# A change to a kernel

A Trainium2 kernel in raw Bass. Each change is traced through the code before it is run; then its result is given, and at the end why.

## The inputs

From the reference program:

~~~python
kernel_name = 'mk_dlrm_tower_d1_rec_r8_3a6445'
~~~

The reference program's inputs, by name, type and shape:

~~~text
dense_ctx: float32 [512, 16]
ids: int32 [512, 39]
tbl_0: float32 [1250, 16]
tbl_1: float32 [1250, 16]
tbl_2: float32 [12500, 16]
tbl_3: float32 [1250, 16]
tbl_4: float32 [125000, 16]
tbl_5: float32 [1250, 16]
tbl_6: float32 [1250, 16]
tbl_7: float32 [12500, 16]
tbl_8: float32 [125000, 16]
tbl_9: float32 [1250, 16]
tbl_10: float32 [125000, 16]
tbl_11: float32 [1000, 16]
tbl_12: float32 [1000, 16]
tbl_13: float32 [125000, 16]
tbl_14: float32 [1000, 16]
tbl_15: float32 [125000, 16]
tbl_16: float32 [1250, 16]
tbl_17: float32 [1250, 16]
tbl_18: float32 [1250, 16]
tbl_19: float32 [125000, 16]
tbl_20: float32 [1250, 16]
tbl_21: float32 [1250, 16]
tbl_22: float32 [12500, 16]
tbl_23: float32 [12500, 16]
tbl_24: float32 [12500, 16]
tbl_25: float32 [12500, 16]
tbl_26: float32 [125000, 16]
tbl_27: float32 [125000, 16]
tbl_28: float32 [1000, 16]
tbl_29: float32 [1000, 16]
tbl_30: float32 [1250, 16]
tbl_31: float32 [125000, 16]
tbl_32: float32 [125000, 16]
tbl_33: float32 [12500, 16]
tbl_34: float32 [1250, 16]
tbl_35: float32 [125000, 16]
tbl_36: float32 [1000, 16]
tbl_37: float32 [12500, 16]
tbl_38: float32 [1250, 16]
W_top1: float32 [272, 512]
b_top1: float32 [512]
W_top2: float32 [512, 256]
b_top2: float32 [256]
W_top3: float32 [256, 1]
L0_rec_W1: float32 [128, 39, 39]
L0_rec_b1: float32 [128]
L0_rec_W2: float32 [128, 128, 39]
L0_rec_b2: float32 [128]
~~~

## The kernel

This version passes the check below.

~~~python
import concourse.bass as bass
from concourse import mybir
from contextlib import ExitStack
TABLES = 39
def build_tower(nc, dense_t, ids_t, field_base, table, w1_fwd, w1_rev, b1, w2_t, b2, w_top1, b_top1, w_top2,
                b_top2, w_top3, y_out):
    F32, F32R, I32 = mybir.dt.float32, mybir.dt.float32r, mybir.dt.int32
    ALU = mybir.AluOpType
    ACT = mybir.ActivationFunctionType
    AXES = mybir.AxisListType.XY
    P = 128
    FIELDS = TABLES
    D = table.shape[1]
    S = b1.shape[0]
    BATCH = y_out.shape[0]
    TILES = 4
    NS = TILES * P
    SB = NS // D
    TD = D // TILES
    STEPS = BATCH // SB
    LEAD = 3
    GF = P // SB
    GATHERS = -(-FIELDS // GF)
    g_rows = [min(P, (FIELDS - GF * j) * SB) for j in range(GATHERS)]
    SHIFTS = (FIELDS + 1) // 2
    PAIRS = FIELDS * SHIFTS
    KS = P // FIELDS
    KR = KS * FIELDS
    KT = -(-SHIFTS // KS)
    k_rows = [min(KR, PAIRS - KR * t) for t in range(KT)]
    WIDE = FIELDS + SHIFTS - 1
    STORES = sum((n >= GF) + (n % GF > 0) for n in (FIELDS, WIDE - FIELDS))
    STEP_X0 = FIELDS * TILES
    GM = 4
    KINDS = "AVAVAAVAAV"
    NG = len(KINDS)
    groups = [(g, min(GM, FIELDS - GM * g)) for g in range(NG)]
    V_GROUPS = [x for x in groups if KINDS[x[0]] == "V"]
    A_GROUPS = [x for x in groups if KINDS[x[0]] == "A"]
    NV, NA = len(V_GROUPS), len(A_GROUPS)
    V_OPS = sum(n for _, n in V_GROUPS)
    ADDS = NA - 2
    V_RING, A_RING = 2, 4
    assert (TILES * NV) % V_RING == 0 and (TILES * NA) % A_RING == 0
    assert KINDS[-1] == "V" and GM * NG >= FIELDS and all(n == GM for _, n in A_GROUPS)
    T_AT = 22
    X0_AT = T_AT + 2
    P2_AT = 14
    P2T_AT = P2_AT + 2
    L1_AT = [11, 14, 18, 21, 25, 28, 32]
    PAIRS_AT = [at - 4 for at in L1_AT]
    RELU_AT = L1_AT[-1] + 1
    LO_AT = RELU_AT + 2
    P1_AT = 3
    GATHER_FROM = 1
    FINISH_AT = [(2, 1), (2, 2), (2, 3), (3, 0), (3, 1)]
    MLP_AT = [17, 20, 23, 26, 29, 33, 36]
    RELUS_AT = [at + 2 for at in MLP_AT]
    HID1, HID2 = w_top1.shape[1], w_top2.shape[1]
    C1, C2 = HID1 // P, HID2 // P
    DENSE = dense_t.shape[0]
    assert len(MLP_AT) == C1 + C2 + 1 and C1 == A_RING and C2 == 2
    NF = BATCH - SB
    FRONT, LAST = slice(0, NF), slice(NF, BATCH)
    ctx = ExitStack()
    with ctx:
        def sb(name, shape, dt=F32):
            return ctx.enter_context(nc.sbuf_tensor(name, shape, dt))
        def pb(name, shape):
            return ctx.enter_context(nc.psum_tensor(name, shape, F32))
        def sem(name):
            return ctx.enter_context(nc.semaphore(name))
        ids_in_sb = sb("ids_in_sb", [P, STEPS * GATHERS], I32)
        base_sb = sb("base_sb", [P, STEPS * GATHERS], I32)
        ids_sb = sb("ids_sb", [P, STEPS * GATHERS], I32)
        ids_step = sb("ids_step", [P, GATHERS], I32)
        rows_first = sb("rows_first", [P, GATHERS * D])
        rows_second = sb("rows_second", [P, GATHERS * D])
        scratch = nc.dram_tensor("x0_scratch", (STEPS, WIDE, NS), F32, kind="Internal").ap()
        x0 = sb("x0", [P, STEPS * STEP_X0])
        near = sb("near", [KR, NS])
        far = sb("far", [KR, KT, NS])
        pairs = sb("pairs", [KR, KT, NS])
        ident = sb("ident", [P, P])
        ones = sb("ones", [P, P])
        sel_low = sb("sel_low", [P, SB])
        sel = sb("sel", [P, SB])
        w1f = sb("w1f", [KR, KT, S])
        w1r = sb("w1r", [KR, KT, S])
        w1s = sb("w1s", [KR, KT, S])
        w2 = sb("w2", [S, FIELDS * S])
        w2_hi = sb("w2_hi", [S, FIELDS * S], F32R)
        w2_lo = sb("w2_lo", [S, FIELDS * S], F32R)
        b1c = sb("b1c", [S, 1])
        b2r = sb("b2r", [P, S])
        x1 = sb("x1", [S, NS])
        x1_hi = sb("x1_hi", [S, NS], F32R)
        x1_lo = sb("x1_lo", [S, NS], F32R)
        prod = sb("prod", [P, NA, GM * S])
        psum_g = sb("psum_g", [P, 2, GM * S])
        acc = sb("acc", [P, 2, 2 * S])
        fold = sb("fold", [P, GM * S])
        total = sb("total", [P, S])
        p2 = sb("p2", [P, 2, S])
        p1_t = sb("p1_t", [S, BATCH])
        p2_t = sb("p2_t", [S, BATCH])
        dense = sb("dense", [DENSE, BATCH])
        wt1 = sb("wt1", [P, 2, HID1])
        wt1_dense = sb("wt1_dense", [DENSE, HID1])
        wt2 = sb("wt2", [P, C1, HID2])
        wt3 = sb("wt3", [P, C2])
        bt1 = sb("bt1", [P, C1])
        bt2 = sb("bt2", [P, C2])
        hid1 = sb("hid1", [P, C1, BATCH])
        hid2 = sb("hid2", [P, C2, BATCH])
        y_sb = sb("y_sb", [1, BATCH])
        yv = [pb(f"yv{i}", [P, GM * S]) for i in range(V_RING)]
        ya = [pb(f"ya{i}", [P, GM * S]) for i in range(A_RING)]
        side_ps = pb("side_ps", [P, NS])
        x0_ps = side_ps[:, 0:TILES * KR]
        p2_ps = side_ps[:, NS - SB:NS]
        x1_ps = pb("x1_ps", [P, NS])
        ids_in = sem("ids_in")
        w1_in = sem("w1_in")
        w2_in = sem("w2_in")
        bias_in = sem("bias_in")
        mlp_in = sem("mlp_in")
        ones_set = sem("ones_set")
        ident_set = sem("ident_set")
        ids_based = sem("ids_based")
        ids_staged = sem("ids_staged")
        rows_in = sem("rows_in")
        w1_fold = sem("w1_fold")
        w2_hi_set = sem("w2_hi_set")
        w2_lo_set = sem("w2_lo_set")
        sel_low_set = sem("sel_low_set")
        sel_set = sem("sel_set")
        scratch_in = sem("scratch_in")
        factors_in = sem("factors_in")
        x0_full = sem("x0_full")
        x0_set = sem("x0_set")
        pairs_done = sem("pairs_done")
        l1_done = sem("l1_done")
        x1_done = sem("x1_done")
        hi_done = sem("hi_done")
        lo_done = sem("lo_done")
        p1_done = sem("p1_done")
        ya_full = sem("ya_full")
        yv_full = sem("yv_full")
        prod_done = sem("prod_done")
        added = sem("added")
        macs = sem("macs")
        fold_a = sem("fold_a")
        fold_b = sem("fold_b")
        fold_c = sem("fold_c")
        fold_d = sem("fold_d")
        p2_done = sem("p2_done")
        p2_full = sem("p2_full")
        p2_set = sem("p2_set")
        h1_full = sem("h1_full")
        h1_set = sem("h1_set")
        h1_last_a = sem("h1_last_a")
        h1_last_v = sem("h1_last_v")
        h2_full = sem("h2_full")
        h2_set = sem("h2_set")
        h2_last_a = sem("h2_last_a")
        h2_last_v = sem("h2_last_v")
        y_full = sem("y_full")
        y_set = sem("y_set")
        y_stored = sem("y_stored")
        def x0_scalar(i, q, m):
            return x0[:, bass.ds(i * STEP_X0 + (q * FIELDS + m), 1)]
        def w2_cols(w, g, n):
            return w[:, GM * g * S:(GM * g + n) * S]
        block = ctx.enter_context(nc.Block())
        @block.sync
        def _(sp):
            sp.dma_start(ids_in_sb[:], ids_t).then_inc(ids_in, 16)
            sp.dma_start(base_sb[:], field_base).then_inc(ids_in, 16)
            full = KR * (KT - 1)
            for dst, src in ((w1f, w1_fwd), (w1r, w1_rev)):
                sp.dma_start(dst[:, 0:KT - 1, :],
                             src[0:full, :].rearrange("(t p) s -> p t s", p=KR)).then_inc(w1_in, 16)
                sp.dma_start(dst[0:k_rows[-1], KT - 1, :], src[full:PAIRS, :]).then_inc(w1_in, 16)
            sp.dma_start(b1c[:], b1.rearrange("(s a) -> s a", a=1)).then_inc(bias_in, 16)
            sp.dma_start(b2r[:], b2.partition_broadcast(P)).then_inc(bias_in, 16)
            sp.dma_start(w2[:], w2_t).then_inc(w2_in, 16)
            def store_rows(i, rows):
                sp.wait_ge(rows_in, (i + 1) * (16 * GATHERS))
                base = i * (WIDE * NS)
                for at, n in ((0, FIELDS), (FIELDS, WIDE - FIELDS)):
                    whole, left = n // GF, n % GF
                    if whole:
                        to = bass.AP(scratch.tensor, base + at * NS, [[D, P], [P * D, whole], [1, D]])
                        sp.dma_start(to, rows[:, 0:whole * D].rearrange("p (j d) -> p j d", d=D)
                                     ).then_inc(scratch_in, 16)
                    if left:
                        to = bass.AP(scratch.tensor, base + (at + whole * GF) * NS, [[D, left * SB], [1, D]])
                        sp.dma_start(to, rows[0:left * SB, whole * D:(whole + 1) * D]).then_inc(scratch_in, 16)
            def spread_factors(i):
                sp.wait_ge(scratch_in, (i + 1) * (16 * STORES))
                if not (isinstance(i, int) and i == 0):
                    sp.wait_ge(l1_done, i)
                base = i * (WIDE * NS)
                for j in range(KS):
                    part = slice(j * FIELDS, (j + 1) * FIELDS)
                    n = len(range(j, SHIFTS, KS))
                    sp.dma_start(near[part, :], bass.AP(scratch.tensor, base, [[NS, FIELDS], [1, NS]])
                                 ).then_inc(factors_in, 16)
                    sp.dma_start(far[part, 0:n, :], bass.AP(scratch.tensor, base + j * NS,
                                                            [[NS, FIELDS], [KS * NS, n], [1, NS]])
                                 ).then_inc(factors_in, 16)
            store_rows(0, rows_first)
            spread_factors(0)
            sp.dma_start(dense[:], dense_t).then_inc(mlp_in, 16)
            sp.dma_start(wt1[:], w_top1[0:2 * P, :].rearrange("(k p) n -> p k n", p=P)).then_inc(mlp_in, 16)
            sp.dma_start(wt1_dense[:], w_top1[2 * P:2 * P + DENSE, :]).then_inc(mlp_in, 16)
            sp.dma_start(wt2[:], w_top2.rearrange("(k p) n -> p k n", p=P)).then_inc(mlp_in, 16)
            sp.dma_start(wt3[:], w_top3).then_inc(mlp_in, 16)
            sp.dma_start(bt1[:], b_top1).then_inc(mlp_in, 16)
            sp.dma_start(bt2[:], b_top2).then_inc(mlp_in, 16)
            store_rows(1, rows_second)
            spread_factors(1)
            store_rows(2, rows_first)
            with nc.sync.Fori(2, STEPS - 1) as i:
                spread_factors(i)
                store_rows(i + 1, rows_second)
            spread_factors(STEPS - 1)
            sp.wait_ge(y_set, 2)
            sp.dma_start(y_out.rearrange("b a -> a b"), y_sb[:]).then_inc(y_stored, 16)
            sp.wait_ge(y_stored, 16)
        @block.gpsimd
        def _(pool):
            def stage_ids(i):
                if isinstance(i, int) and i == 2:
                    pool.wait_ge(scratch_in, 16 * STORES)
                elif not (isinstance(i, int) and i <= 2):
                    pool.wait_ge(scratch_in, i * (16 * STORES))
                if isinstance(i, int) and i > 0:
                    pool.wait_ge(rows_in, i * (16 * GATHERS))
                nc.gpsimd.tensor_copy(ids_step[:], ids_sb[:, bass.ds(i * GATHERS, GATHERS)]).then_inc(ids_staged, 1)
            def gather(j, rows):
                n = g_rows[j]
                nc.gpsimd.indirect_dma_start(
                    out=rows[0:n, j * D:(j + 1) * D], out_offset=None, in_=table,
                    in_offset=bass.IndirectOffsetOnAxis(ap=ids_step[0:n, j:j + 1], axis=0)).then_inc(rows_in, 16)
            def step(i, ahead):
                for q in range(TILES):
                    tile = i * TILES + q
                    out = psum_g[:, q % 2, :]
                    for j in range(ADDS):
                        at = q * ADDS + j - GATHER_FROM
                        if ahead and at == 0:
                            stage_ids(i + LEAD)
                        pool.wait_ge(prod_done, tile * NA + (j + 2))
                        if j == 0:
                            if not (isinstance(i, int) and i == 0 and q < 2):
                                pool.wait_ge(fold_a, tile - 1)
                            before = prod[:, 0, :]
                        else:
                            pool.wait_ge(added, tile * ADDS + j)
                            before = out
                        if ahead and at == 0:
                            pool.wait_ge(ids_staged, i + (LEAD + 1))
                        nc.gpsimd.tensor_tensor(out, before, prod[:, j + 1, :], ALU.add).then_inc(added, 1)
                        slots = TILES * ADDS - GATHER_FROM
                        if ahead and at >= 0:
                            for k in range(at * GATHERS // slots, (at + 1) * GATHERS // slots):
                                gather(k, rows_second)
            pool.wait_ge(ids_in, 32)
            nc.gpsimd.tensor_tensor(ids_sb[:], ids_in_sb[:], base_sb[:], ALU.add).then_inc(ids_based, 1)
            pool.wait_ge(ids_based, 1)
            for i in range(LEAD):
                stage_ids(i)
                pool.wait_ge(ids_staged, i + 1)
                for k in range(GATHERS):
                    gather(k, rows_second if i == 1 else rows_first)
                if i == 0:
                    nc.gpsimd.memset(ones[:], 1.0).then_inc(ones_set, 1)
                    pool.wait_ge(ones_set, 1)
                    nc.gpsimd.affine_select(out=ident[:], in_=ones[:], compare_op=ALU.is_equal, fill=0.0, base=0,
                                            pattern=[[-1, P]], channel_multiplier=1).then_inc(ident_set, 1)
                    nc.gpsimd.affine_select(out=sel_low[:], in_=ones[:, 0:SB], compare_op=ALU.is_ge, fill=0.0,
                                            base=0, pattern=[[-TD, SB]], channel_multiplier=1).then_inc(sel_low_set, 1)
                    pool.wait_ge(sel_low_set, 1)
                    nc.gpsimd.affine_select(out=sel[:], in_=sel_low[:], compare_op=ALU.is_ge, fill=0.0,
                                            base=TD - 1, pattern=[[TD, SB]], channel_multiplier=-1).then_inc(sel_set, 1)
            step(0, True)
            with nc.gpsimd.Fori(1, STEPS - LEAD) as i:
                step(i, True)
            with nc.gpsimd.Fori(STEPS - LEAD, STEPS) as i:
                step(i, False)
        @block.tensor
        def _(pe):
            def transpose_x0(i):
                pe.wait_ge(factors_in, (i + 1) * (32 * KS))
                if not (isinstance(i, int) and i <= 1):
                    pe.wait_ge(p2_set, i - 1)
                for q in range(TILES):
                    last = nc.tensor.transpose(x0_ps[:, q * KR:(q + 1) * KR], near[:, q::TILES],
                                               ident[0:KR, 0:KR])
                last.then_inc(x0_full, 1)
            def sum_p2(i):
                pe.wait_ge(p2_done, (i + 1) * TILES)
                nc.tensor.matmul(p2_ps, p2[:, (TILES - 1) % 2, :], sel[:], start=True, stop=True).then_inc(p2_full, 1)
            def layer1(i, t):
                pe.wait_ge(pairs_done, i * KT + (t + 1))
                if t == 0 and not (isinstance(i, int) and i == 0):
                    pe.wait_ge(x1_done, i)
                n = k_rows[t]
                last = nc.tensor.matmul(x1_ps[:], w1s[0:n, t, :], pairs[0:n, t, :],
                                        start=(t == 0), stop=(t == KT - 1))
                if t == KT - 1:
                    last.then_inc(l1_done, 1)
            def layer2(i, q, g, n):
                tile = i * TILES + q
                static = isinstance(i, int)
                if KINDS[g] == "V":
                    k = V_GROUPS.index((g, n))
                    if not (static and tile * NV + k < V_RING):
                        back = k - V_RING
                        done = sum(m for _, m in V_GROUPS[:back % NV + 1]) + (back // NV) * V_OPS
                        pe.wait_ge(macs, tile * V_OPS + done)
                    bank, full = yv[(q * NV + k) % V_RING], yv_full
                else:
                    k = A_GROUPS.index((g, n))
                    if not (static and tile * NA + k < A_RING):
                        pe.wait_ge(prod_done, tile * NA + (k - A_RING + 1))
                    bank, full = ya[(q * NA + k) % A_RING], ya_full
                out = bank[:, 0:n * S]
                hi, lo = x1_hi[:, q * P:(q + 1) * P], x1_lo[:, q * P:(q + 1) * P]
                nc.tensor.matmul(out, hi, w2_cols(w2_hi, g, n), start=True, stop=False)
                nc.tensor.matmul(out, hi, w2_cols(w2_lo, g, n), start=False, stop=False)
                nc.tensor.matmul(out, lo, w2_cols(w2_hi, g, n), start=False, stop=True).then_inc(full, 1)
            def hidden1(out, c, rows_of, start, stop):
                for k, (w, x) in enumerate(rows_of):
                    last = nc.tensor.matmul(out, w[:, c * P:(c + 1) * P], x, start=start and k == 0,
                                            stop=stop and k == len(rows_of) - 1)
                return last
            def front_mlp(u):
                if u < C1:
                    if u == 0:
                        pe.wait_ge(mlp_in, 16 * 7)
                        pe.wait_ge(x1_done, STEPS)
                        pe.wait_ge(p1_done, STEPS - 1)
                        pe.wait_ge(p2_set, STEPS - 1)
                    else:
                        pe.wait_ge(h1_set, u)
                    hidden1(x1_ps[:, 0:NF], u, ((wt1[:, 0, :], p1_t[:, FRONT]), (wt1_dense, dense[:, FRONT]),
                                                (wt1[:, 1, :], p2_t[:, FRONT])), True, True).then_inc(h1_full, 1)
                elif u < C1 + C2:
                    c = u - C1
                    if c == 0:
                        pe.wait_ge(h1_set, C1)
                    else:
                        pe.wait_ge(h2_set, c)
                    for k in range(C1):
                        last = nc.tensor.matmul(x1_ps[:, 0:NF], wt2[:, k, c * P:(c + 1) * P],
                                                hid1[:, k, FRONT], start=(k == 0), stop=(k == C1 - 1))
                    last.then_inc(h2_full, 1)
                else:
                    pe.wait_ge(h2_set, C2)
                    for k in range(C2):
                        last = nc.tensor.matmul(x1_ps[0:1, 0:NF], wt3[:, k:k + 1], hid2[:, k, FRONT],
                                                start=(k == 0), stop=(k == C2 - 1))
                    last.then_inc(y_full, 1)
            def last_mlp():
                pe.wait_ge(p1_done, STEPS)
                for c in range(C1):
                    pe.wait_ge(prod_done, STEPS * TILES * NA - (A_RING - 1 - c))
                    hidden1(ya[c][:, 0:SB], c, ((wt1[:, 0, :], p1_t[:, LAST]), (wt1_dense, dense[:, LAST])),
                            True, False)
                sum_p2(STEPS - 1)
                pe.wait_ge(p2_set, STEPS)
                for c in range(C1):
                    hidden1(ya[c][:, 0:SB], c, ((wt1[:, 1, :], p2_t[:, LAST]),), False, True).then_inc(h1_full, 1)
                pe.wait_ge(y_set, 1)
                for k in range(C1):
                    if k % 2 == 0:
                        pe.wait_ge(h1_last_a, k // 2 + 1)
                    else:
                        pe.wait_ge(h1_last_v, k // 2 + 1)
                    for c in range(C2):
                        last = nc.tensor.matmul((x1_ps, yv[0])[c][:, 0:SB], wt2[:, k, c * P:(c + 1) * P],
                                                hid1[:, k, LAST], start=(k == 0), stop=(k == C1 - 1))
                        if k == C1 - 1:
                            last.then_inc(h2_full, 1)
                for k in range(C2):
                    if k % 2 == 0:
                        pe.wait_ge(h2_last_a, k // 2 + 1)
                    else:
                        pe.wait_ge(h2_last_v, k // 2 + 1)
                    last = nc.tensor.matmul(yv[1][0:1, 0:SB], wt3[:, k:k + 1], hid2[:, k, LAST],
                                            start=(k == 0), stop=(k == C2 - 1))
                last.then_inc(y_full, 1)
            def step(i, ahead):
                first = isinstance(i, int) and i == 0
                for q in range(TILES):
                    if q == 0:
                        pe.wait_ge(lo_done, i * 2 + 1)
                    if q == TILES - 1:
                        pe.wait_ge(lo_done, i * 2 + 2)
                    for g, n in groups:
                        layer2(i, q, g, n)
                        at = q * NG + g
                        if at == P2_AT and not first:
                            pe.wait_ge(x0_set, i + 1)
                            sum_p2(i - 1)
                        if ahead and at == T_AT:
                            transpose_x0(i + 1)
                        if ahead and at in L1_AT:
                            layer1(i + 1, L1_AT.index(at))
                        if not ahead and at in MLP_AT:
                            front_mlp(MLP_AT.index(at))
            pe.wait_ge(ident_set, 1)
            pe.wait_ge(sel_set, 1)
            transpose_x0(0)
            pe.wait_ge(w1_fold, 2)
            for t in range(KT):
                layer1(0, t)
            pe.wait_ge(w2_hi_set, 1)
            pe.wait_ge(w2_lo_set, 1)
            step(0, True)
            with nc.tensor.Fori(1, STEPS - 1) as i:
                step(i, True)
            step(STEPS - 1, False)
            last_mlp()
        @block.scalar
        def _(act):
            def copy_x0(i):
                act.wait_ge(x0_full, i + 1)
                nc.scalar.copy(x0[:, bass.ds(i * STEP_X0, STEP_X0)].rearrange("p (q m) -> p q m", q=TILES),
                               x0_ps.rearrange("p (q m) -> p q m", q=TILES)[:, :, 0:FIELDS]).then_inc(x0_set, 1)
            def copy_p2(i):
                act.wait_ge(p2_full, i + 1)
                nc.scalar.copy(p2_t[:, bass.ds(i * SB, SB)], p2_ps).then_inc(p2_set, 1)
            def relu_x1(i):
                act.wait_ge(l1_done, i + 1)
                if not (isinstance(i, int) and i == 0):
                    act.wait_ge(lo_done, i * 2)
                    act.wait_ge(p1_done, i)
                nc.scalar.activation(x1[:].rearrange("s (q k) -> s q k", q=TILES),
                                     x1_ps[:].rearrange("s (k q) -> s q k", q=TILES), ACT.Relu,
                                     bias=b1c[:, 0:1]).then_inc(x1_done, 1)
            def split_hi(i, part):
                cols = slice(0, NS - P) if part == 0 else slice(NS - P, NS)
                act.wait_ge(x1_done, i + 1)
                if not (isinstance(i, int) and i == 0):
                    act.wait_ge(yv_full, i * (TILES * NV) - (NV if part == 0 else 0))
                nc.scalar.copy(x1_hi[:, cols], x1[:, cols]).then_inc(hi_done, 1)
            def products(i, q, k):
                g, n = A_GROUPS[k]
                tile = i * TILES + q
                act.wait_ge(ya_full, tile * NA + (k + 1))
                if not (isinstance(i, int) and tile == 0):
                    if k <= ADDS:
                        act.wait_ge(added, (tile - 1) * ADDS + max(k, 1))
                    else:
                        act.wait_ge(fold_a, tile)
                bank = ya[(q * NA + k) % A_RING]
                for j in range(n):
                    last = nc.scalar.activation(prod[:, k, j * S:(j + 1) * S], bank[:, j * S:(j + 1) * S],
                                                ACT.Copy, scale=x0_scalar(i, q, GM * g + j))
                last.then_inc(prod_done, 1)
            def front_mlp(u):
                if u < C1:
                    act.wait_ge(h1_full, u + 1)
                    nc.scalar.activation(hid1[:, u, FRONT], x1_ps[:, 0:NF], ACT.Relu,
                                         bias=bt1[:, u:u + 1]).then_inc(h1_set, 1)
                elif u < C1 + C2:
                    c = u - C1
                    act.wait_ge(h2_full, c + 1)
                    nc.scalar.activation(hid2[:, c, FRONT], x1_ps[:, 0:NF], ACT.Relu,
                                         bias=bt2[:, c:c + 1]).then_inc(h2_set, 1)
                else:
                    act.wait_ge(y_full, 1)
                    nc.scalar.copy(y_sb[:, FRONT], x1_ps[0:1, 0:NF]).then_inc(y_set, 1)
            def last_mlp():
                copy_p2(STEPS - 1)
                for c in range(0, C1, 2):
                    act.wait_ge(h1_full, C1 + c + 1)
                    nc.scalar.activation(hid1[:, c, LAST], ya[c][:, 0:SB], ACT.Relu,
                                         bias=bt1[:, c:c + 1]).then_inc(h1_last_a, 1)
                for c in range(0, C2, 2):
                    act.wait_ge(h2_full, C2 + c + 1)
                    nc.scalar.activation(hid2[:, c, LAST], (x1_ps, yv[0])[c][:, 0:SB], ACT.Relu,
                                         bias=bt2[:, c:c + 1]).then_inc(h2_last_a, 1)
                act.wait_ge(y_full, 2)
                nc.scalar.copy(y_sb[:, LAST], yv[1][0:1, 0:SB]).then_inc(y_set, 1)
            def step(i, ahead):
                for q in range(TILES):
                    for g, n in groups:
                        if KINDS[g] == "A":
                            products(i, q, A_GROUPS.index((g, n)))
                        at = q * NG + g
                        if ahead and at == X0_AT:
                            copy_x0(i + 1)
                        if at == P2T_AT and not (isinstance(i, int) and i == 0):
                            copy_p2(i - 1)
                        if ahead and at == RELU_AT:
                            relu_x1(i + 1)
                            split_hi(i + 1, 0)
                        if not ahead and at in RELUS_AT:
                            front_mlp(RELUS_AT.index(at))
                if ahead:
                    split_hi(i + 1, 1)
            act.wait_ge(w2_in, 16)
            nc.scalar.copy(w2_hi[:], w2[:]).then_inc(w2_hi_set, 1)
            act.wait_ge(bias_in, 32)
            copy_x0(0)
            relu_x1(0)
            split_hi(0, 0)
            split_hi(0, 1)
            step(0, True)
            with nc.scalar.Fori(1, STEPS - 1) as i:
                step(i, True)
            step(STEPS - 1, False)
            last_mlp()
        @block.vector
        def _(dve):
            def multiply_pairs(i, t):
                if t == 0:
                    dve.wait_ge(factors_in, (i + 1) * (32 * KS))
                    if not (isinstance(i, int) and i == 0):
                        dve.wait_ge(l1_done, i)
                n = k_rows[t]
                nc.vector.tensor_tensor(pairs[0:n, t, :], near[0:n, :], far[0:n, t, :],
                                        ALU.mult).then_inc(pairs_done, 1)
            def split_lo(i, part):
                cols = slice(0, NS - P) if part == 0 else slice(NS - P, NS)
                dve.wait_ge(hi_done, i * 2 + (part + 1))
                nc.vector.tensor_tensor(x1_lo[:, cols], x1[:, cols], x1_hi[:, cols], ALU.subtract).then_inc(lo_done, 1)
            def sum_x1(i):
                dve.wait_ge(x1_done, i + 1)
                nc.vector.tensor_reduce(p1_t[:, bass.ds(i * SB, SB)], x1[:].rearrange("s (q b e) -> s b q e", q=TILES, e=TD),
                                        AXES, ALU.add).then_inc(p1_done, 1)
            def mac_group(i, q, k, first):
                g, n = V_GROUPS[k]
                tile = i * TILES + q
                dve.wait_ge(yv_full, tile * NV + (k + 1))
                bank = yv[(q * NV + k) % V_RING]
                for j in range(n):
                    op = sum(m for _, m in V_GROUPS[:k]) + j
                    half = acc[:, q % 2, (op % 2) * S:(op % 2 + 1) * S]
                    y = bank[:, j * S:(j + 1) * S]
                    x = x0_scalar(i, q, GM * g + j)
                    if op == 0:
                        nc.vector.scalar_tensor_tensor(out=half, in0=y, scalar=x, in1=b2r[:], op0=ALU.mult,
                                                       op1=ALU.add).then_inc(macs, 1)
                    elif op == 1:
                        nc.vector.tensor_scalar(half, y, x, None, ALU.mult).then_inc(macs, 1)
                    else:
                        dve.wait_ge(macs, tile * V_OPS + (op - 1))
                        nc.vector.scalar_tensor_tensor(out=half, in0=y, scalar=x, in1=half, op0=ALU.mult,
                                                       op1=ALU.add).then_inc(macs, 1)
                    if (k, j) in FINISH_AT and not (first and q == 0):
                        part = FINISH_AT.index((k, j))
                        if q > 0:
                            finish_tile(i, q - 1, part)
                        else:
                            finish_tile(i - 1, TILES - 1, part)
            def finish_tile(i, q, part):
                tile = i * TILES + q
                begun = isinstance(i, int) and tile == 0
                if part == 0:
                    dve.wait_ge(added, (tile + 1) * ADDS)
                    dve.wait_ge(prod_done, (tile + 1) * NA)
                    if not begun:
                        dve.wait_ge(fold_d, tile)
                    nc.vector.tensor_tensor(fold[:], psum_g[:, q % 2, :], prod[:, NA - 1, :], ALU.add).then_inc(fold_a, 1)
                if part == 1:
                    dve.wait_ge(fold_a, tile + 1)
                    nc.vector.tensor_tensor(fold[:, 0:2 * S], fold[:, 0:2 * S], fold[:, 2 * S:4 * S], ALU.add).then_inc(fold_b, 1)
                if part == 2:
                    dve.wait_ge(fold_b, tile + 1)
                    dve.wait_ge(macs, (tile + 1) * V_OPS)
                    nc.vector.tensor_tensor(fold[:, 0:2 * S], fold[:, 0:2 * S], acc[:, q % 2, :], ALU.add).then_inc(fold_c, 1)
                if part == 3:
                    dve.wait_ge(fold_c, tile + 1)
                    if not begun:
                        dve.wait_ge(p2_done, tile)
                    nc.vector.tensor_tensor(total[:], fold[:, 0:S], fold[:, S:2 * S], ALU.add).then_inc(fold_d, 1)
                if part == 4:
                    dve.wait_ge(fold_d, tile + 1)
                    out, before = p2[:, q % 2, :], p2[:, 1 - q % 2, :]
                    if q == 1 and not (isinstance(i, int) and i == 0):
                        dve.wait_ge(p2_full, i)
                    if q == 0:
                        nc.vector.tensor_scalar(out, total[:], 0.0, None, ALU.max).then_inc(p2_done, 1)
                    else:
                        dve.wait_ge(p2_done, tile)
                        nc.vector.scalar_tensor_tensor(out=out, in0=total[:], scalar=0.0, in1=before, op0=ALU.max,
                                                       op1=ALU.add).then_inc(p2_done, 1)
            def last_mlp():
                for c in range(1, C1, 2):
                    dve.wait_ge(h1_full, C1 + c + 1)
                    nc.vector.tensor_scalar(hid1[:, c, LAST], ya[c][:, 0:SB], bt1[:, c:c + 1], 0.0,
                                            ALU.add, ALU.max).then_inc(h1_last_v, 1)
                for c in range(1, C2, 2):
                    dve.wait_ge(h2_full, C2 + c + 1)
                    nc.vector.tensor_scalar(hid2[:, c, LAST], (x1_ps, yv[0])[c][:, 0:SB], bt2[:, c:c + 1], 0.0,
                                            ALU.add, ALU.max).then_inc(h2_last_v, 1)
            def step(i, first, ahead):
                for q in range(TILES):
                    for g, n in groups:
                        if KINDS[g] == "V":
                            mac_group(i, q, V_GROUPS.index((g, n)), first)
                        at = q * NG + g
                        if at == P1_AT:
                            sum_x1(i)
                        if ahead > 0 and at in PAIRS_AT:
                            multiply_pairs(i + 1, PAIRS_AT.index(at))
                        if ahead > 0 and at == LO_AT:
                            split_lo(i + 1, 0)
                if ahead > 0:
                    split_lo(i + 1, 1)
            dve.wait_ge(w1_in, 16 * 4)
            nc.vector.tensor_tensor(w1s[:, 0:KT - 1, :], w1f[:, 0:KT - 1, :], w1r[:, 0:KT - 1, :],
                                    ALU.add).then_inc(w1_fold, 1)
            dve.wait_ge(w1_fold, 1)
            nc.vector.tensor_copy(w1s[0:FIELDS, 0, :], w1f[0:FIELDS, 0, :])
            nc.vector.tensor_tensor(w1s[0:k_rows[-1], KT - 1, :], w1f[0:k_rows[-1], KT - 1, :],
                                    w1r[0:k_rows[-1], KT - 1, :], ALU.add).then_inc(w1_fold, 1)
            dve.wait_ge(w2_hi_set, 1)
            nc.vector.tensor_tensor(w2_lo[:], w2[:], w2_hi[:], ALU.subtract).then_inc(w2_lo_set, 1)
            dve.wait_ge(bias_in, 32)
            for t in range(KT):
                multiply_pairs(0, t)
            split_lo(0, 0)
            split_lo(0, 1)
            step(0, True, 1)
            with nc.vector.Fori(1, STEPS - 1) as i:
                step(i, False, 1)
            step(STEPS - 1, False, 0)
            for part in range(len(FINISH_AT)):
                finish_tile(STEPS - 1, TILES - 1, part)
            last_mlp()
def kernel(**inputs):
    import numpy as np
    import concourse.bacc as bacc
    from concourse import mybir as mb
    from concourse.bass_utils import run_bass_kernel_spmd
    fields = TABLES
    shifts = (fields + 1) // 2
    m = np.tile(np.arange(fields), shifts)
    far = (m + np.repeat(np.arange(shifts), fields)) % fields
    w1 = np.asarray(inputs["L0_rec_W1"])
    def columns(a):
        return np.asarray(a).reshape(-1, 128).T
    def by_partition(a):
        a = np.pad(a, ((0, 0), (0, -fields % 4))).reshape(-1, 32, (fields + 3) // 4, 4)
        return a.transpose(3, 1, 0, 2).reshape(128, -1)
    ids = np.asarray(inputs["ids"])
    tables = [np.asarray(inputs[f"tbl_{f}"]) for f in range(fields)]
    starts = np.array([sum(t.shape[0] for t in tables[:f]) for f in range(fields)], ids.dtype)
    arrays = {
        "dense_t": np.asarray(inputs["dense_ctx"]).T,
        "ids_t": by_partition(ids),
        "field_base": by_partition(np.broadcast_to(starts, ids.shape)),
        "table": np.concatenate(tables),
        "w1_fwd": w1[:, m, far].T,
        "w1_rev": w1[:, far, m].T,
        "b1": inputs["L0_rec_b1"],
        "w2_t": np.asarray(inputs["L0_rec_W2"]).transpose(1, 2, 0).reshape(128, -1),
        "b2": inputs["L0_rec_b2"],
        "w_top1": inputs["W_top1"], "b_top1": columns(inputs["b_top1"]),
        "w_top2": inputs["W_top2"], "b_top2": columns(inputs["b_top2"]),
        "w_top3": columns(inputs["W_top3"]),
    }
    arrays = {k: np.ascontiguousarray(a) for k, a in arrays.items()}
    batch = ids.shape[0]
    nc = bacc.Bacc("TRN2", target_bir_lowering=False, num_devices=1)
    aps = {k: nc.dram_tensor(k, a.shape, mb.dt.from_np(a.dtype), kind="ExternalInput").ap() for k, a in arrays.items()}
    y_out = nc.dram_tensor("y_out", (batch, 1), mb.dt.float32, kind="ExternalOutput").ap()
    build_tower(nc, y_out=y_out, **aps)
    result = run_bass_kernel_spmd(nc, [arrays], core_ids=[0])
    return result.results[0]["y_out"]
~~~

## The check

Each version is built for the chip and then run in the instruction-level simulator with its race detector on. The run must end, and the outputs must be finite and agree with the reference within bounds. A version can fail by a data race, a semaphore race, a deadlock, NaN or inf, wrong values, a read of memory that it has not written, or a refusal by the build. The simulator fills memory that was never written with NaN and refuses most reads of bytes that still belong to an earlier tile. The race detector takes semaphore waits and drains, with what follows from them, as order. Queue order serves between TensorE's matmuls and transposes, except in the row-tile case below; on another engine it does not order a compute instruction's write after an earlier compute instruction's read, whatever the distance. It also counts as data races, when nothing orders them, two engines on one PSUM bank and 32-partition quadrant, reads included; two matmuls from different row tiles of one tiling mode into one bank and quadrant; and two Pool instructions in which different Q7 cores both read or both write the same 16 partitions, the cores being counted from each operand's start partition. A wait on an engine's compute instruction covers its earlier compute instructions. Most reads of SBUF or PSUM bytes last written under another tensor's name are refused, padding included.

## Change 1, to the kernel above

~~~diff
--- before.py
+++ after.py
@@ -47,14 +47,14 @@
     X0_AT = T_AT + 2
     P2_AT = 14
     P2T_AT = P2_AT + 2
-    L1_AT = [11, 14, 18, 21, 25, 28, 32]
-    PAIRS_AT = [at - 4 for at in L1_AT]
+    L1_AT = [13, 14, 18, 22, 25, 28, 32]
+    PAIRS_AT = [7, 10, 12, 17, 22, 25, 28]
     RELU_AT = L1_AT[-1] + 1
     LO_AT = RELU_AT + 2
-    P1_AT = 3
-    GATHER_FROM = 1
-    FINISH_AT = [(2, 1), (2, 2), (2, 3), (3, 0), (3, 1)]
-    MLP_AT = [17, 20, 23, 26, 29, 33, 36]
+    P1_AT = 9
+    GATHER_FROM = 3
+    FINISH_AT = [(1, 3), (2, 1), (2, 3), (3, 0), (3, 2)]
+    MLP_AT = [18, 21, 24, 27, 30, 34, 37]
     RELUS_AT = [at + 2 for at in MLP_AT]
     HID1, HID2 = w_top1.shape[1], w_top2.shape[1]
     C1, C2 = HID1 // P, HID2 // P
@@ -130,6 +130,7 @@
         ids_based = sem("ids_based")
         ids_staged = sem("ids_staged")
         rows_in = sem("rows_in")
+        rows1_in = sem("rows1_in")
         w1_fold = sem("w1_fold")
         w2_hi_set = sem("w2_hi_set")
         w2_lo_set = sem("w2_lo_set")
@@ -186,7 +187,12 @@
             sp.dma_start(b2r[:], b2.partition_broadcast(P)).then_inc(bias_in, 16)
             sp.dma_start(w2[:], w2_t).then_inc(w2_in, 16)
             def store_rows(i, rows):
-                sp.wait_ge(rows_in, (i + 1) * (16 * GATHERS))
+                if isinstance(i, int) and i == 1:
+                    sp.wait_ge(rows1_in, 16 * GATHERS)
+                elif isinstance(i, int) and i == 0:
+                    sp.wait_ge(rows_in, 16 * GATHERS)
+                else:
+                    sp.wait_ge(rows_in, i * (16 * GATHERS))
                 base = i * (WIDE * NS)
                 for at, n in ((0, FIELDS), (FIELDS, WIDE - FIELDS)):
                     whole, left = n // GF, n % GF
@@ -232,18 +238,13 @@
         @block.gpsimd
         def _(pool):
             def stage_ids(i):
-                if isinstance(i, int) and i == 2:
-                    pool.wait_ge(scratch_in, 16 * STORES)
-                elif not (isinstance(i, int) and i <= 2):
-                    pool.wait_ge(scratch_in, i * (16 * STORES))
-                if isinstance(i, int) and i > 0:
-                    pool.wait_ge(rows_in, i * (16 * GATHERS))
+                pool.wait_ge(scratch_in, i * (16 * STORES))
                 nc.gpsimd.tensor_copy(ids_step[:], ids_sb[:, bass.ds(i * GATHERS, GATHERS)]).then_inc(ids_staged, 1)
-            def gather(j, rows):
+            def gather(j, ids, rows, done=rows_in):
                 n = g_rows[j]
                 nc.gpsimd.indirect_dma_start(
                     out=rows[0:n, j * D:(j + 1) * D], out_offset=None, in_=table,
-                    in_offset=bass.IndirectOffsetOnAxis(ap=ids_step[0:n, j:j + 1], axis=0)).then_inc(rows_in, 16)
+                    in_offset=bass.IndirectOffsetOnAxis(ap=ids[0:n, j:j + 1], axis=0)).then_inc(done, 16)
             def step(i, ahead):
                 for q in range(TILES):
                     tile = i * TILES + q
@@ -261,20 +262,23 @@
                             pool.wait_ge(added, tile * ADDS + j)
                             before = out
                         if ahead and at == 0:
-                            pool.wait_ge(ids_staged, i + (LEAD + 1))
+                            pool.wait_ge(ids_staged, i + 1)
                         nc.gpsimd.tensor_tensor(out, before, prod[:, j + 1, :], ALU.add).then_inc(added, 1)
                         slots = TILES * ADDS - GATHER_FROM
                         if ahead and at >= 0:
                             for k in range(at * GATHERS // slots, (at + 1) * GATHERS // slots):
-                                gather(k, rows_second)
+                                gather(k, ids_step, rows_second)
             pool.wait_ge(ids_in, 32)
             nc.gpsimd.tensor_tensor(ids_sb[:], ids_in_sb[:], base_sb[:], ALU.add).then_inc(ids_based, 1)
             pool.wait_ge(ids_based, 1)
             for i in range(LEAD):
-                stage_ids(i)
-                pool.wait_ge(ids_staged, i + 1)
+                if i == 2:
+                    pool.wait_ge(scratch_in, 16 * STORES)
                 for k in range(GATHERS):
-                    gather(k, rows_second if i == 1 else rows_first)
+                    if i == 1:
+                        gather(k, ids_sb[:, i * GATHERS:(i + 1) * GATHERS], rows_second, rows1_in)
+                    else:
+                        gather(k, ids_sb[:, i * GATHERS:(i + 1) * GATHERS], rows_first)
                 if i == 0:
                     nc.gpsimd.memset(ones[:], 1.0).then_inc(ones_set, 1)
                     pool.wait_ge(ones_set, 1)
~~~

### Trace

1. The hunks, in order.
 - Schedule constants: `L1_AT`, `PAIRS_AT`, `P1_AT`, `GATHER_FROM`, `FINISH_AT` and `MLP_AT` (with `RELUS_AT`). Among others they touch `pairs`, `x1_ps`, `fold`, `acc`, `p2`, `hid1`, `hid2` and their semaphores.
 - New semaphore `rows1_in`.
 - `store_rows` waits: `rows_in` 160 for step 0, `rows1_in` 160 for step 1, otherwise `rows_in` i*160.
 - `stage_ids` keeps only the `scratch_in` wait. `gather` takes an id source and a semaphore.
 - `step` on Pool waits `ids_staged` i+1.
 - The prologue gathers straight from `ids_sb`, with set 2 behind `scratch_in`.

2. Sizes. `by_partition` implies SB=32, D=16, GF=4, GATHERS=10. KS=3, KR=117, KT=7 (last rows 78), WIDE=58, and STORES=2+2=4, which is 64 on `scratch_in` per step. NV=4, NA=6, V_OPS=15, ADDS=4. V group 3 has n=3.

3. Can `rows_in` be met by the wrong gathers? Sets 0, 2, 3, ... increment it. Store 0 waits 160. Set 2 is issued only after `pool.wait_ge(scratch_in, 16 * STORES)`, so after store 0, which itself waited for 160. Store 2 waits 320, which is sets 0 and 2. Set 3 waits `scratch_in` 192, hence store 2, and store 3 then waits 480 for sets 0, 2 and 3. In the loop `store_rows(i + 1, ...)` takes the else branch and waits (i+1)*160, again the exact total. Set 1 is alone on `rows1_in`. Each threshold has one meaning.

4. Can `scratch_in` be ambiguous? SP issues store 1 after `spread_factors(0)` has waited 64, and each later store comes after the preceding spread. Pool's 64 therefore means store 0. Pool's (i+3)*64 means stores 0 through i+2, since store i+3 needs set i+3, which follows that wait. Closed.

5. Are the row buffers safe with the Pool `rows_in` wait gone? `rows_first` is used by sets 0 and 2; set 2 follows store 0. `rows_second` is used by set 1, then 3 and on; set 3 follows stores 0 to 2, and set s follows store s-1. Sets 0 and 1 may be in flight together, but they have different destinations and separate semaphores, as the Trainium skill's DMA page asks of transfers in flight together.

6. Who reads `ids_step` when `tensor_copy` overwrites it? The gathers of set s-1. Store s-1 was issued after SP waited for those gathers, and Pool has waited for that store's completion. The removed wait is implied. At step 0 no gather has used `ids_step`, because the prologue reads `ids_sb`, written before `ids_based` was waited on. Offset columns are 10k through 10k+9 in rows up to 128, in bounds. Closed.

7. Does the staging count match? Step 0 stages once and waits 1; step i stages once more and waits i+1. With GATHER_FROM=3, `at == 0` is q=0, j=3. Slots are 16-3=13; at=12 gives k up to 130//13=10, so all ten gathers are issued. The stage and its wait precede the first gather.

8. Can Pool's wait at q=0, j=3 cycle? For step i it needs store i+2. SP needs `l1_done` i+1, produced in step i-1, and set i+2, issued in Pool step i-1. For i=0 these are the startup `layer1` and prologue set 2. No cycle.

9. `pairs` against `layer1`: DVE positions 7,10,12,17,22,25,28 feed PE positions 13,14,18,22,25,28,32. Each DVE position is at or before its consumer; at 22, 25 and 28 they are equal. Does the equality hang? PE issues `layer2` for that position before `layer1`, and DVE there has only needed V groups up to 19, 23 and 26. It closes. Overwrite of `pairs` still waits `l1_done`. `near` is reloaded only after the last `layer1` at 32, behind the transpose at 22.

10. The PE order at 14 is `sum_p2(i-1)` then `layer1`. `p2_done` i*4 comes from DVE at group 9 (k=3, j=2), which needs PE only up to 9. At 22 the transpose precedes `layer1`; it needs `p2_set` i from ACT at 16. The side bank hand-over between PE and ACT remains guarded by `x0_full`, `x0_set`, `p2_full` and `p2_set`.

11. FINISH_AT: is (3,2) reached? n=3 gives j=2, yes; (1,3) has n=4. All five parts run. Part 0 now at g=3 of tile T waits for T's predecessor: `added` 4T and `prod_done` 6T. ACT's sixth product of T-1 needs `fold_a` T-1, made by DVE in tile T-1; Pool tile T-1 needs `fold_a` T-2. PE reaches A group 8 of T-1 without needing DVE beyond T-1. Between steps, ACT's `relu_x1` at 33 needs pairs from DVE 28, and the last of tile 3's products follow; DVE waits for `prod_done` at position 3 of the next step. No cycle.

12. DVE writes after its own reads need waits. `acc[:, q % 2]` is read by part 2 at (2,3) and rewritten two tiles on. PE's `macs` wait covers only through op 12, which precedes part 2. Is the read uncovered? Part 3 at (3,0) waits `fold_c` on DVE before the next tile begins, so it is covered. `fold` is guarded by `fold_d`, `total` by `p2_done`, and `p2[:,1]` by `p2_full` i, raised by PE at 14 before DVE at 29.

13. `sum_x1` at 9 reads `x1`; ACT overwrites it at 33 after `p1_done` i+1. In the last step the front MLP at 18 needs `p1_done` STEPS-1, from earlier steps, and `last_mlp` needs STEPS.

14. MLP pairs PE/ACT: 18/20, 21/23, 24/26, 27/29, 30/32, 34/36, 37/39. Every PE use waits for the previous ACT read: 21 after 20, 24 after 23, 27 after 26, 30 after 29, 34 after 32, 37 after 36. ACT 20 first takes A group 20, which PE issues before blocking at 21. Position 39 exists, being the last. `x1_ps` is never written during an ACT read.

15. Forecast. No fault was found. The riskiest access is the `ids_step` overwrite; it is closed by `sp.wait_ge(rows_in, i * (16 * GATHERS))` followed by the `scratch_in` wait. The remaining doubt is the tight equal positions of step 9 and the twenty gathers outstanding at startup. The version should pass.

Verdict before the run: it passes the check (chance of passing: 90 in 100).

### Result

The version passed the check.

## Why change 1 passed

A near version failed with a semaphore race:

~~~text
SemaphoreRace: SP (I-62) waits for semaphore $109 rows_in >= 160, which can be met by Pool (I-172) (incremented it to 16), Pool (I-175) (incremented it to 32), Pool (I-178) (incremented it to 48), Pool (I-181) (incremented it to 64), Pool (I-184) (incremented it to 80), Pool (I-187) (incremented it to 96), Pool (I-190) (incremented it to 112), Pool (I-193) (incremented it to 128), Pool (I-196) (incremented it to 144), Pool (I-199) (incremented it to 160) and also by Pool (I-193) (incremented it to 128), Pool (I-196) (incremented it to 144), Pool (I-199) (incremented it to 160), Pool (I-208) (incremented it to 176), Pool (I-211) (incremented it to 192), Pool (I-214) (incremented it to 208), P [cut]
~~~

From that version to this one (the hunks that bear on the fault; one other is left out):

~~~diff
--- before.py
+++ after.py
@@ -131,4 +131,5 @@
         ids_staged = sem("ids_staged")
         rows_in = sem("rows_in")
+        rows1_in = sem("rows1_in")
         w1_fold = sem("w1_fold")
         w2_hi_set = sem("w2_hi_set")
@@ -187,5 +188,10 @@
             sp.dma_start(w2[:], w2_t).then_inc(w2_in, 16)
             def store_rows(i, rows):
-                sp.wait_ge(rows_in, (i + 1) * (16 * GATHERS))
+                if isinstance(i, int) and i == 1:
+                    sp.wait_ge(rows1_in, 16 * GATHERS)
+                elif isinstance(i, int) and i == 0:
+                    sp.wait_ge(rows_in, 16 * GATHERS)
+                else:
+                    sp.wait_ge(rows_in, i * (16 * GATHERS))
                 base = i * (WIDE * NS)
                 for at, n in ((0, FIELDS), (FIELDS, WIDE - FIELDS)):
@@ -235,9 +241,9 @@
                 pool.wait_ge(scratch_in, i * (16 * STORES))
                 nc.gpsimd.tensor_copy(ids_step[:], ids_sb[:, bass.ds(i * GATHERS, GATHERS)]).then_inc(ids_staged, 1)
-            def gather(j, ids, rows):
+            def gather(j, ids, rows, done=rows_in):
                 n = g_rows[j]
                 nc.gpsimd.indirect_dma_start(
                     out=rows[0:n, j * D:(j + 1) * D], out_offset=None, in_=table,
-                    in_offset=bass.IndirectOffsetOnAxis(ap=ids[0:n, j:j + 1], axis=0)).then_inc(rows_in, 16)
+                    in_offset=bass.IndirectOffsetOnAxis(ap=ids[0:n, j:j + 1], axis=0)).then_inc(done, 16)
             def step(i, ahead):
                 for q in range(TILES):
@@ -270,5 +276,8 @@
                     pool.wait_ge(scratch_in, 16 * STORES)
                 for k in range(GATHERS):
-                    gather(k, ids_sb[:, i * GATHERS:(i + 1) * GATHERS], rows_second if i == 1 else rows_first)
+                    if i == 1:
+                        gather(k, ids_sb[:, i * GATHERS:(i + 1) * GATHERS], rows_second, rows1_in)
+                    else:
+                        gather(k, ids_sb[:, i * GATHERS:(i + 1) * GATHERS], rows_first)
                 if i == 0:
                     nc.gpsimd.memset(ones[:], 1.0).then_inc(ones_set, 1)
~~~

The risky place is the startup, where Pool now issues the gathers of set 1 without having waited for those of set 0. If both sets incremented `rows_in`, the total of 160 that SP awaits before the first store could be reached with some of set 1's increments in place of set 0's. The near version did this: `gather` always ended in `.then_inc(rows_in, 16)`, and its message says that `rows_in >= 160` can be met by the increments to 16 through 160 and also by later ones, to 176, 192 and 208. Ten gathers of 16 make 160, so the later ones belong to set 1, the next gathers that Pool issues.

Here set 1 goes through `gather(k, ids_sb[:, i * GATHERS:(i + 1) * GATHERS], rows_second, rows1_in)`, and store 1 waits for `rows1_in`. Set 2 does increment `rows_in`, but only after `pool.wait_ge(scratch_in, 16 * STORES)`, hence after store 0 has passed its own wait. Later stores wait for `i * (16 * GATHERS)`, the exact total with set 1 left out. The rule comes from the message, and the DMA page of the Trainium skill states the same hazard for two DMAs in flight on one semaphore.

On a chip. No chip run of this version is shown, and a pass in the simulator leaves that open.

The trace in hindsight. The forecast was right. Step 3 decided it, with step 5 on the row buffers.

Step 9 is false in "at 22, 25 and 28 they are equal". Paired by index, the DVE positions 17, 22, 25 and 28 feed the PE positions 22, 25, 28 and 32, so every DVE position is before its consumer. The bound of 19 for position 22 is also wrong: DVE has needed V group 21 by then.

Step 12's "through op 12" holds as a count only: the wait covers twelve ops, `op` 0 to 11 in the code, and part 2 at (2,3) is issued right after `op` 11. The read by part 2 is indeed left uncovered by that wait, and `fold_c` covers it.

The waits behind step 14's "21 after 20" and the rest are those on `h1_set` and `h2_set`.

The pass settles step 15's doubt on the gathers outstanding at startup, for the checker. Its other doubt rests on the equal positions of step 9, which do not exist.

To carry over. When a change lets two groups of DMAs be in flight together by removing a wait, check that no wait for the first group's total can be filled by the second group's increments, and recount every later threshold on both semaphores.
